# A change to a kernel

A Trainium2 kernel in raw Bass for eight cores. Each change is traced through the code before it is run; then its result is given, and at the end why.

## The inputs

From the reference program:

~~~python
kernel_name = 'mk_lm_tower_d2_tok_ids2048_r4_9e42ef'
~~~

The reference program's inputs, by name, type and shape, before any split over the cores:

~~~text
x: int32 [4, 512]
L0_tok_ts_w: float32 [129]
L0_tok_pos_w: float32 [1023]
L0_attn_wq_a: float32 [384, 512]
L0_attn_q_norm_w: float32 [384]
L0_attn_wq_b: float32 [3072, 384]
L0_attn_wkv_a: float32 [192, 512]
L0_attn_kv_norm_w: float32 [128]
L0_attn_wkv_b: float32 [4096, 128]
L0_attn_wo: float32 [512, 2048]
L0_ffn_w_gate_up: float32 [2816, 512]
L0_ffn_w_down: float32 [512, 1408]
L1_attn_wq: float32 [512, 512]
L1_attn_wk: float32 [512, 256]
L1_attn_wv: float32 [512, 256]
L1_attn_wo: float32 [512, 512]
L1_ffn_c_fc: float32 [512, 2048]
L1_ffn_c_proj: float32 [512, 2048]
~~~

## The kernel

This version passes the check below. Parts that the changes do not touch are left out, as marked.

~~~python
from contextlib import ExitStack
import numpy as np
import concourse.bass as bass
from concourse import mybir
F32 = mybir.dt.float32
F32R = mybir.dt.float32r
BF16 = mybir.dt.bfloat16
I32 = mybir.dt.int32
ALU = mybir.AluOpType
ACT = mybir.ActivationFunctionType
AX = mybir.AxisListType.X
P = 128
NCORES = 8
S = 512
D = 512
TT = S // P
NT = TT
KT = D // P
QT = TT // 2
NH = 16
LORA = 128
QLORA = 384
QK = QLORA // P
ROPE = 64
QKV0 = QLORA + LORA + ROPE
SCALE0 = float(LORA + ROPE) ** -0.5
# ... lines 27 to 30 left out
PAIRS, HALVES, HALF = NH // 2, NH, S // 2
# ... lines 32 to 40 left out
C_ROPEQ, C_ALL = C_N, C_N + 2 * S
def constants(half):
# ... lines 43 to 46 left out
    pos = np.arange(S, dtype=np.float32)
    inv = (1.0 / 10000.0 ** (np.arange(0, ROPE, 2, dtype=np.float32) / ROPE)).astype(np.float32)
    ang = (pos[:, None] * inv[None, :]).astype(np.float32)
    cos, sin = np.cos(ang), np.sin(ang)
    c[:, C_ROPEQ:C_ROPEQ + S] = np.concatenate([cos] * 4, 1).T
    c[:, C_ROPEQ + S:C_ALL] = np.concatenate([sin, -sin] * 2, 1).T
    k = np.concatenate([cos, cos, -sin, sin], 1).reshape(TT, P, 2 * ROPE)
    c[:, C_ROPEK:C_ROPEK + TT * 2 * ROPE] = k.transpose(1, 0, 2).reshape(P, -1)
# ... lines 55 to 57 left out
    t = np.concatenate([np.repeat(cos, 2, 1), np.stack([-sin, sin], -1).reshape(S, HD)], 1)
# ... lines 59 to 65 left out
def small_rows(ts_w, q_norm_w, kv_norm_w, following):
# ... lines 67 to 69 left out
    c[:, S_QN:S_QN + QK] = q_norm_w.reshape(QK, P).T
# ... lines 71 to 73 left out
    c[:, S_EXT:S_EXT + NT * 4] = np.concatenate([following.reshape(NT * 4, 32).T] * 4, 0).view(np.float32)
    return c
def tower_kernel(nc, a, out):
    ctx = ExitStack()
    with ctx:
        def sb(name, shape, dt=F32, c=ctx, side="left"):
            return c.enter_context(nc.sbuf_tensor(name, shape, dt, side=side))
# ... lines 81 to 88 left out
        PS = ctx.enter_context(nc.psum_tensor("PS", [P, 8, 512], F32))
        H = sb("H", [P, NT, D])
        CST = sb("CST", [P, C_N])
# ... lines 92 to 96 left out
        LNS = sb("LNS", [P, 9, NT])
# ... lines 98 to 102 left out
        TSC, QNW, KVW = SML[:, S_TS:S_TS + PASSES], SML[:, S_QN:S_QN + QK], SML[:, S_KV:S_KV + 1]
        EXT = SML[:, S_EXT:S_EXT + NT * 4].bitcast(I32)
        GRP, ID32 = SML[:, S_GRP:S_GRP + 1], SML[:, S_ID32:S_ID32 + 32]
        QNS = sb("QNS", [P, QK], F32)
# ... lines 107 to 112 left out
        def barrier(eng, clears=False):
# ... lines 114 to 123 left out
        wqk_scr = nc.dram_tensor("wqk_scr", [NH, P, QK, LORA], F32, kind="Internal").ap()
        TOK = sb("TOK", [P, NT, D])
# ... lines 126 to 128 left out
        WVO = sb("WVO", [P, NH - NT, D], c=arena_w)
        def head_out_weights(h):
            if TOK_HEAD <= h < TOK_HEAD + NT:
                return TOK[:, h - TOK_HEAD, :]
            return WVO[:, h if h < TOK_HEAD else h - NT, :]
# ... lines 134 to 137 left out
        WQKE = sb("WQKE", [P, 2, QK, LORA], F32, arena_l, "right")
        WA = sb("WA", [P, KT, QKV0], F32, arena_l, "right")
        QH, QLO, CH_, CLO, KH, KLO, VH, VLO, NOP = 0, 3, 6, 7, 8, 9, 10, 11, 12
        arena_h = ExitStack()
        OPS = sb("OPS", [P, NOP, S], F32R, arena_h)
        WQ = sb("WQ", [P, 2, QK, P], F32, arena_h)
        WH = sb("WH", [P, 2, QK, P], F32R, arena_h)
        WL = sb("WL", [P, 2, QK, P], F32R, arena_h)
        WR = sb("WR", [P, 2, QK, P], F32, arena_h)
        WRH = sb("WRH", [P, 2, QK, P], F32R, arena_h)
        WRL = sb("WRL", [P, 2, QK, P], F32R, arena_h)
        TRIG = sb("TRIG", [P, 2, S], F32, arena_h)
        PARTS = 2
        SPAN = 4 * S // PARTS
        with ExitStack() as ar:
            XB = sb("XB", [P, S], I32, ar)
            EXTF = sb("EXTF", [P, NT * 4], F32, ar)
            BITS = sb("BITS", [P, 2, 4 * S], I32, ar)
            EXB = sb("EXB", [P, 2, 4 * S], BF16, ar)
            MSK = sb("MSK", [P, PASSES, 4 * S], BF16, ar)
            POSW = sb("POSW", [P, S + D - P], F32, ar)
# ... lines 159 to 165 left out
            SSQ = sb("SSQ", [P, NT, 2], F32, ar)
            MSQ = sb("MSQ", [P, NT, 2], F32, ar)
            RMS = sb("RMS", [P, NT, 2], F32, ar)
            KR = sb("KR", [P, 2, 2, ROPE], F32, ar)
            QL = sb("QL", [P, 2, QLORA], F32, ar)
            CN = sb("CN", [P, 2, LORA], F32, ar)
            KP = sb("KP", [P, 2, 2 * ROPE], F32, ar)
# ... lines 173 to 176 left out
        mask_used = early_sem("mask_used"); h_ready = early_sem("h_ready")
# ... lines 178 to 189 left out
        trig_loaded = sem("trig_loaded"); rh_ready = sem("rh_ready"); rl_ready = sem("rl_ready"); qn_ps = sem("qn_ps")
        wh_ready = sem("wh_ready"); wl_ready = sem("wl_ready"); qp_ps = sem("qp_ps")
        QK_BANK, VO_BANK, RAW_BANK, ROPE_BANK, TURN_BANK0, XT_BANK0 = 2, 3, 4, 5, 6, 7
        HIS, LOS = QK + 3, QK + 2
        RAW_Q, RAW_C = PS[:, RAW_BANK, 0:QLORA], PS[:, RAW_BANK, QLORA:QLORA + LORA]
        RAW_K, KP_TURNED = PS[:, ROPE_BANK, 0:ROPE], PS[:, ROPE_BANK, P:2 * P]
# ... lines 196 to 215 left out
        def split_weights(eng, h):
# ... lines 217 to 220 left out
            eng.tensor_scalar(WH[:, u, :, :], WQ[:, u, :, :], 1.0, 1.0, ALU.mult, ALU.mult).then_inc(wh_ready, 1)
            eng.wait_ge(wh_ready, h + 1)
            eng.tensor_tensor(WL[:, u, :, :], WQ[:, u, :, :], WH[:, u, :, :].bitcast(F32), ALU.subtract)\
               .then_inc(wl_ready, 1)
        def split_rope_weights(eng, p):
            u = p % 2
            eng.wait_ge(wr_loaded[u], 16 * (p // 2 + 1))
            if p >= 2:
                eng.wait_ge(qp_ps, 2 * p - 2)
            eng.tensor_scalar(WRH[:, u, :, :], WR[:, u, :, :], 1.0, 1.0, ALU.mult, ALU.mult).then_inc(rh_ready, 1)
            eng.wait_ge(rh_ready, p + 1)
            eng.tensor_tensor(WRL[:, u, :, :], WR[:, u, :, :], WRH[:, u, :, :].bitcast(F32), ALU.subtract)\
               .then_inc(rl_ready, 1)
        def e_sync(eng):
# ... lines 235 to 237 left out
            eng.dma_start(POSW[:, :], bass.AP(a["pos_w"].tensor, 0, [[1, P], [1, S + D - P]])).then_inc(s_pos, 16)
            eng.dma_start(CST[:, :], a["consts"][:, 0:C_N]).then_inc(s_const, 16)
            w_load(eng, 3)
            eng.dma_start(WA[:, :, :], a["waT"].rearrange("(k p) n -> p k n", p=P)).then_inc(s_wa, 16)
            for h in range(NH):
                w_store(eng, h)
                if h + W0_AHEAD < NH:
                    w_load(eng, h + W0_AHEAD)
                if h == 6:
                    for p in range(2):
                        rope_weights(eng, p)
                if h == 8:
                    for u in range(2):
                        eng.wait_ge(wqk_out[u], 16)
                        head_weights(eng, u, u)
                    eng.dma_start(TRIG[:, :, :], a["consts"][:, C_ROPEQ:].rearrange("p (r n) -> p r n", r=2))\
                       .then_inc(trig_loaded, 16)
            eng.wait_ge(trig_loaded, 16)
        def e_pool(eng):
            eng.memset(NHALF[:, :], -0.5).then_inc(s_pre, 1)
            eng.memset(ONES[:, :], 1.0).then_inc(s_pre, 1)
            def value_low(n):
                eng.wait_ge(hi_ready, HIS * (n + 1))
                f = OPS[:, :, n * P:(n + 1) * P]
                eng.tensor_tensor(f[:, VLO, :], CN[:, n % 2, :], f[:, VH, :].bitcast(F32), ALU.subtract).then_inc(vlo_ready, 1)
            def rstd(n):
                eng.wait_ge(ln_var_ready, n + 1)
                eng.tensor_tensor(LNS[:, LRSTD, n:n + 1], LNS[:, LSQ, n:n + 1], NHALF[:, 0:1], ALU.pow).then_inc(ln_ready, 1)
            def rms(n):
                eng.wait_ge(ssq_ready, 2 * n + 2)
                eng.tensor_scalar(MSQ[:, n, :], SSQ[:, n, :], 1e-6, 1.0, ALU.add, ALU.mult).then_inc(msq_ready, 1)
                eng.wait_ge(msq_ready, n + 1)
                eng.tensor_tensor(RMS[:, n, :], MSQ[:, n, :], NHALF[:, 0:2], ALU.pow).then_inc(rms_ready, 1)
            rstd(0)
            rstd(1)
            rms(0)
            value_low(0)
            rstd(2)
# ... lines 276 to 283 stand in the diff
            for h in range(2):
                split_weights(eng, h)
            value_low(3)
        def e_act(eng):
            def exponent(n):
                if n >= 2:
                    eng.wait_ge(mask_ready, (n - 1) * PASSES)
# ... lines 291 to 293 left out
            def weights(*heads):
                for h in heads:
                    u = h % 2
                    eng.wait_ge(wqk_ps, h + 1)
                    if h >= 2:
                        eng.wait_ge(wqk_out[u], 16 * (h // 2))
                    eng.activation(flat(WQKE[:, u, :, :]), PS[:, QK_BANK, 0:QLORA], ACT.Copy).then_inc(wqk_sb, 1)
                    eng.wait_ge(wvo_ps, h + 1)
                    eng.activation(head_out_weights(h), PS[:, VO_BANK, :], ACT.Copy, scale=KVW).then_inc(wvo_sb, 1)
            def xnt(n):
# ... lines 304 to 306 left out
                eng.activation(flat(XNT[:, n % 2, :, :]), PS[:, XT_BANK0, :], ACT.Copy).then_inc(xt_ready, 1)
# ... lines 308 to 313 left out
            def latents(n):
# ... lines 315 to 318 left out
                eng.activation(CN[:, n % 2, :], RAW_C, ACT.Copy, scale=RMS[:, n, 0:1]).then_inc(latent_ready, 1)
                eng.activation(QL[:, n % 2, :], RAW_Q, ACT.Copy, scale=RMS[:, n, 1:2]).then_inc(latent_ready, 1)
            def high(n):
                f = OPS[:, :, n * P:(n + 1) * P]
                eng.wait_ge(kt_ps, n + 1)
                eng.activation(f[:, KH, :], KP_TURNED, ACT.Copy).then_inc(hi_ready, 1)
                for k in range(QK):
                    eng.activation(f[:, QH + k, :], PS[:, TURN_BANK0, k * P:(k + 1) * P], ACT.Copy, scale=QNS[:, k:k + 1])\
                       .then_inc(hi_ready, 1)
                eng.activation(f[:, CH_, :], C_TURNED, ACT.Copy, scale=KVW).then_inc(hi_ready, 1)
                eng.activation(f[:, VH, :], CN[:, n % 2, :], ACT.Copy).then_inc(hi_ready, 1)
            eng.dma_start(XB[:, :], a["x"].to_broadcast([P, S])).then_inc(s_ids, 16)
            exponent(0)
            weights(0)
            exponent(1)
            weights(1)
            weights(2)
            exponent(2)
            weights(3)
            weights(4)
# ... lines 339 to 342 left out
            weights(5)
# ... lines 344 to 346 left out
            weights(6)
            squares(1)
            latents(1)
            weights(7)
            high(1)
            xnt(2)
            weights(8, 9)
            squares(2)
            latents(2)
            xnt(3)
# ... lines 357 to 362 stand in the diff
            weights(14)
            high(3)
            weights(15)
        def e_dve(eng):
            def table_parts():
                k = 0
                for part in range(3):
# ... lines 370 to 375 left out
                    if part < 2:
                        eng.tensor_tensor(TSR[:, part, :], src, TSF[:, part, :], ALU.subtract).then_inc(s_tab, 1)
# ... lines 378 to 382 left out
            def expo(n):
                if n >= 2:
                    eng.wait_ge(exb_ready, PARTS * (n - 1))
                for r in range(4):
                    eng.tensor_scalar(BITS[:, n % 2, r * S:(r + 1) * S].bitcast(F32), XB[:, :], EXTF[:, 4 * n + r:4 * n + r + 1],
                                      None, ALU.subtract).then_inc(diff_ready, 1)
# ... lines 389 to 392 left out
            def masks(n, q0, q1):
                for q in range(q0, q1):
# ... lines 395 to 398 left out
                    eng.tensor_scalar(MSK[:, q, :], EXB[:, n % 2, :], GRP, float(BPP * q),
                                      ALU.subtract, ALU.is_equal).then_inc(mask_ready, 1)
            def add_pos(n):
# ... lines 402 to 404 left out
                eng.tensor_tensor(H[:, n, :], PS[:, n % 2, :], POSW[:, n * P:n * P + D], ALU.add).then_inc(h_ready, 1)
            def moments(n):
                eng.wait_ge(h_ready, n + 1)
# ... lines 408 to 411 left out
                eng.tensor_scalar(LNS[:, LSQ, n:n + 1], MV[:, n, 1:2], 1e-5, None, ALU.add).then_inc(ln_var_ready, 1)
            def norm(n):
# ... lines 414 to 416 left out
                eng.tensor_scalar(XN[:, n % 2, :], H[:, n, :], MV[:, n, 0:1], LNS[:, LRSTD, n:n + 1], ALU.subtract, ALU.mult)\
                   .then_inc(xn_ready, 1)
            def rope_key(n):
# ... lines 420 to 425 left out
                ropek = CST[:, C_ROPEK + n * 2 * ROPE:C_ROPEK + (n + 1) * 2 * ROPE]
                eng.tensor_tensor(KR[:, u, 0, :], RAW_K, ropek[:, 0:ROPE], ALU.mult).then_inc(kr_done, 1)
                eng.tensor_tensor(KR[:, u, 1, 0:32], RAW_K[:, 32:64], ropek[:, ROPE:ROPE + 32], ALU.mult).then_inc(kr_done, 1)
                eng.tensor_tensor(KR[:, u, 1, 32:64], RAW_K[:, 0:32], ropek[:, ROPE + 32:2 * ROPE], ALU.mult).then_inc(kr_done, 1)
                eng.wait_ge(kr_done, n * 3 + 3)
                for r in range(2):
                    eng.tensor_tensor(KP[:, u, r * ROPE:(r + 1) * ROPE], KR[:, u, 0, :], KR[:, u, 1, :],
                                      ALU.add).then_inc(kp_ready, 1)
            def low(n):
                f = OPS[:, :, n * P:(n + 1) * P]
                eng.wait_ge(hi_ready, HIS * n + 1)
                eng.tensor_tensor(f[:, KLO, :], KP_TURNED, f[:, KH, :].bitcast(F32), ALU.subtract).then_inc(lo_ready, 1)
                eng.wait_ge(hi_ready, HIS * n + QK + 2)
                for k in range(QK):
                    eng.scalar_tensor_tensor(f[:, QLO + k, :], PS[:, TURN_BANK0, k * P:(k + 1) * P], QNS[:, k:k + 1],
                                             f[:, QH + k, :].bitcast(F32), ALU.mult, ALU.subtract).then_inc(lo_ready, 1)
                eng.scalar_tensor_tensor(f[:, CLO, :], C_TURNED, KVW, f[:, CH_, :].bitcast(F32),
                                         ALU.mult, ALU.subtract).then_inc(lo_ready, 1)
# ... lines 444 to 476 left out
            moments(2)
            masks(3, 4, 6)
            norm(2)
            masks(3, 6, PASSES)
            rope_key(1)
            low(1)
            add_pos(3)
# ... lines 484 to 490 stand in the diff
            def weights(*heads):
                for h in heads:
                    u = h % W0_AHEAD
                    eng.wait_ge(w_loaded[u], 48 * (h // W0_AHEAD) + 48)
                    if h:
                        eng.wait_ge(wqk_sb, h)
                    for k in range(QK):
                        mm = eng.matmul(PS[:, QK_BANK, k * P:(k + 1) * P], WQN[:, u, k * P:(k + 1) * P], WKV[:, u, 0, :],
                                        start=True, stop=True)
                    mm.then_inc(wqk_ps, 1)
                    if h:
                        eng.wait_ge(wvo_sb, h)
                    eng.matmul(PS[:, VO_BANK, :], WKV[:, u, 1, :], WOT[:, u, :], start=True, stop=True).then_inc(wvo_ps, 1)
            def buckets(n, q0, q1):
                for q in range(q0, q1):
                    eng.wait_ge(mask_ready, n * PASSES + q + 1)
                    if q == 0 and n >= 2:
                        eng.wait_ge(h_ready, n - 1)
                    for part in range(3):
                        for r in range(4):
                            mm = eng.matmul(PS[32 * r:32 * r + 32, n % 2, :], TAB[:, part, q, :],
                                            MSK[:, q, r * S:(r + 1) * S],
# ... lines 513 to 536 left out
            def turn(n):
# ... lines 538 to 544 left out
                for k in range(QK):
                    mm = eng.transpose(PS[:, TURN_BANK0, k * P:(k + 1) * P], QL[:, u, k * P:(k + 1) * P], ident)
                mm.then_inc(kt_ps, 1)
            weights(0)
# ... lines 549 to 551 left out
            weights(1)
            buckets(0, 3, PASSES)
            weights(2)
            buckets(1, 0, 2)
            weights(3)
            buckets(1, 2, PASSES)
            xt(0)
            weights(4)
# ... lines 560 to 564 left out
            weights(5)
# ... lines 566 to 568 left out
            weights(6)
            for k in range(KT):
                buckets(3, k, k + 1)
                raw(1, k)
            weights(7)
            buckets(3, KT, PASSES)
            turn(1)
            xt(2)
# ... lines 577 to 583 stand in the diff
            weights(13, 14)
            turn(3)
            weights(15)
        arena_l.close()
        def pipeline(step, lag):
            for n in range(NT + lag):
                step(n, n % 2, lambda d: 0 <= n + d < NT)
# ... lines 591 to 611 left out
        def ring_load(eng, i):
# ... lines 613 to 616 left out
            elif i < NATURAL:
                t, c = divmod(i - T1, 2)
                src = a["w_down"].rearrange("(p t) k -> t p k", p=P)[t][:, c * CUT:(c + 1) * CUT]
            elif i < NATURAL + KT * 4:
                k, c = divmod(i - NATURAL, 4)
# ... lines 622 to 634 left out
        def sum_load(eng, i):
# ... lines 636 to 638 left out
            if i < SUMS // 2:
                k, c = divmod(i, FF // D)
# ... lines 641 to 684 left out
        def piece_rows(i):
            j = i - NATURAL
            if j < KT * 4:
                k, c = divmod(j, 4)
# ... lines 689 to 696 left out
        def weight_round(eng, i):
            eng.wait_ge(fw_mul, i - NATURAL + 1)
            eng.tensor_scalar(piece_rows(i)[1], FW[:, i % RING, 0:ring_cols(i)], MAGIC, MAGIC, ALU.add, ALU.subtract)\
# ... lines 700 to 702 left out
                return range(0)
            return range(NATURAL + MULS * (h - MULS_AT), NATURAL + MULS * (h + 1 - MULS_AT))
        def weight_dve(eng, h, j):
            if h < SCALE_AT:
                weight_peak(eng, PEAKS * h + j)
            elif h == SCALE_AT and j == 0:
                weight_scales(eng)
# ... lines 710 to 720 stand in the diff
            PR = sb("PR", [P, TT, S], F32, ar)
            PTH = sb("PTH", [P, TT, S], F32R, ar)
            PTL = sb("PTL", [P, TT, S], F32R, ar)
            OTH = sb("OTH", [P, 2, S], F32R, ar)
            OTL = sb("OTL", [P, 2, S], F32R, ar)
            VOH = sb("VOH", [P, 2, D], F32R, ar)
            VOL = sb("VOL", [P, 2, D], F32R, ar)
# ... lines 728 to 741 left out
        def piece_load(eng, i):
# ... lines 743 to 745 left out
            if i < PIECES // 2:
                k, c = divmod(i, 2)
# ... lines 748 to 753 left out
        def mean_dve(eng):
            eng.wait_ge(mean_ps, 1)
            sums = PS[:, 4, 0:SUMS].rearrange("p (w i) -> p w i", w=2)
            eng.tensor_reduce(WSUM[:, :], sums, AX, ALU.add).then_inc(mean_ready, 1)
# ... lines 758 to 761 left out
        def piece_round(eng, i):
# ... lines 763 to 766 left out
            eng.tensor_scalar(w, w, WSC[:, scale:scale + 1], MAGIC, ALU.mult, ALU.add).then_inc(piece_rounded, 1)
# ... lines 768 to 771 left out
        def piece_out(eng, i):
# ... lines 773 to 778 left out
            eng.activation(q, GW[:, i % GRING, :], ACT.Copy, bias=-MAGIC).then_inc(piece_used, 1)
        qn_hi = sem("qn_hi"); qp_prod = sem("qp_prod"); qp_sum = sem("qp_sum"); qp_hi = sem("qp_hi")
        qn_ready = sem("qn_ready"); qp_ready = sem("qp_ready")
# ... lines 782 to 786 left out
        SB, PTB, QB = 4, 6, 7
        HALF_AHEAD, ROTATIONS = 3, 5
        def tile_at(u, i):
            return (SB + 1 - u, 0) if i == 2 else (SB + u, P if i == 1 else 0)
        def rope_psum(j):
            return PS[:, 1 + j if j < HALF_AHEAD else QB, 0:HALF]
        def halves_by(h):
            return min(HALVES, HALF_AHEAD + h)
        def rope_stack(j, e):
            p, i = divmod(j, 2)
            return QPS[:, 2 * (p % 2) + e, i * HALF:(i + 1) * HALF]
        def rows_of(e):
            return slice(e * ROPE, (e + 1) * ROPE)
        def out_part(part):
# ... lines 801 to 806 stand in the diff
            eng.tensor_tensor(VOL[:, u, :], head_out_weights(h), VOH[:, u, :].bitcast(F32), ALU.subtract).then_inc(ready, 1)
        def a_sync(eng):
            for h in range(NH):
                if h == 2:
                    for u in range(2):
                        eng.wait_ge(wqk_out[u], 16 * (NH // 2))
                if h >= 2:
                    eng.wait_ge(wl_ready, h - 1)
                    head_weights(eng, h % 2, h)
                if h % 2 == 0 and h // 2 + 2 < PAIRS:
                    eng.wait_ge(rl_ready, h // 2 + 1)
# ... lines 818 to 820 left out
        def a_pool(eng):
# ... lines 822 to 825 left out
            for h in range(NH):
# ... lines 827 to 833 left out
                    split_weights(eng, h + 2)
                if h % 2 == 0 and h // 2 + 2 < PAIRS:
                    split_rope_weights(eng, h // 2 + 2)
            for n in range(2):
                rstd_pool(eng, n, MV, f_moments_ready, f_var_ready, f_rstd_ready)
                fx_norm_pool(eng, n)
        def a_dve(eng):
# ... lines 841 to 863 stand in the diff
                eng.tensor_reduce(NMX[:, u, i:i + 1], PS[:, bank, col:col + (i + 1) * P], AX, ALU.max, negate=True)\
                   .then_inc(max_ready, 1)
            def tile_recip(h, u, i):
                eng.wait_ge(p_ready, h * TT + i + 1)
                eng.reciprocal(RSUM[:, u, i:i + 1], SUM[:, u, i:i + 1]).then_inc(rs_ready, 1)
            def turned_low(h, u, i):
                eng.wait_ge(pt_hi, h * 3 + i)
                if i == 1:
                    eng.tensor_tensor(PTL[:, 0, 0:P], PS[:, PTB, 0:P], PTH[:, 0, 0:P].bitcast(F32), ALU.subtract)
                col = P if i == 1 else 0
                eng.tensor_tensor(PTL[:, 0:i + 1, i * P:(i + 1) * P],
                                  PS[:, PTB, col:col + (i + 1) * P].rearrange("p (k q) -> p k q", q=P),
                                  PTH[:, 0:i + 1, i * P:(i + 1) * P].bitcast(F32), ALU.subtract).then_inc(pt_ready, 1)
            def head_out(h, u, part=None):
# ... lines 878 to 894 stand in the diff
                tile_recip(h, u, 1)
                tile_recip(h, u, 2)
                if h:
                    head_out(h - 1, 1 - u)
                weight_dve(eng, h, 1)
# ... lines 900 to 922 stand in the diff
            for t in range(2):
                attention_residual(eng, t)
            head_out(NH - 1, 1, 1)
            for i in head_muls(NH - 1):
                weight_round(eng, i)
            fx_dve(eng, 0)
        def a_act(eng):
# ... lines 930 to 939 stand in the diff
                    eng.activation(PTH[:, 0, 0:P], PS[:, PTB, 0:P], ACT.Copy)
                col = P if i == 1 else 0
                eng.activation(PTH[:, 0:i + 1, i * P:(i + 1) * P],
                               PS[:, PTB, col:col + (i + 1) * P].rearrange("p (k q) -> p k q", q=P), ACT.Copy).then_inc(pt_hi, 1)
            def tile_exp(h, u, i):
                bank, col = tile_at(u, i)
                if i == 0 and h:
                    eng.wait_ge(pt_ps, h * 3)
                eng.wait_ge(max_ready, h * TT + max(i, 1) + 1)
                eng.activation(PR[:, i, 0:(i + 1) * P], PS[:, bank, col:col + (i + 1) * P], ACT.Exp,
                               bias=NMX[:, u, i:i + 1], accum_out=SUM[:, u, i:i + 1]).then_inc(p_ready, 1)
            def weights_high(h, u):
                eng.activation(VOH[:, u, :], head_out_weights(h), ACT.Copy).then_inc(vo_hi, 1)
            def out_high(h, u, part=None):
# ... lines 954 to 962 stand in the diff
                tile_exp(h, u, 1)
                tile_exp(h, u, 2)
# ... lines 965 to 976 stand in the diff
                    out_high(h, u, 0)
                for i in pieces[:1]:
# ... lines 979 to 1007 stand in the diff
                if i == 1:
                    eng.wait_ge(qn_ready, h + 1)
                    if h:
                        eng.wait_ge(p_ready, h * TT - 1)
                elif i == 2:
                    if h:
                        eng.wait_ge(p_ready, h * TT)
                else:
                    eng.wait_ge(p_ready, h * TT + 2)
                for r in ((0, 1) if i == 1 else (i,)):
                    w = (r + 1) * P
# ... lines 1019 to 1025 stand in the diff
                    mm = eng.matmul(o[:, t], IDB[:, :], MASKB[:, :], start=False, stop=True)
                mm.then_inc(s_ps, 1)
            def turn(h, u, i):
                eng.wait_ge(pn_ready, h * TT + i + 1)
                if 3 * h + i > 1:
                    eng.wait_ge(pt_ready, h * 3 + i - 1)
                if i == 1:
                    eng.transpose(PS[:, PTB, 0:P], PR[:, 0, 0:P], ident)
                col = P if i == 1 else 0
                for k in range(i + 1):
                    mm = eng.transpose(PS[:, PTB, col + k * P:col + (k + 1) * P], PR[:, i, k * P:(k + 1) * P], ident)
                mm.then_inc(pt_ps, 1)
            def values(h, part=None):
                tokens = out_part(part)
                eng.wait_ge(pt_ready, h * 3 + (1 if part == 0 else 3))
                eng.wait_ge(qp_prod, ROTATIONS * halves_by(h + 1))
# ... lines 1042 to 1048 stand in the diff
                eng.wait_ge(ot_ready, out_count(h, part))
# ... lines 1050 to 1064 stand in the diff
                if h:
                    values(h - 1)
                scores(h, u, 3)
                turn(h, u, 1)
                if more:
                    if h:
                        eng.wait_ge(ot_ready, h)
                    query_latent(h + 1, 1 - u)
                if h:
                    project(h - 1, 1 - u, (0, 1))
# ... lines 1075 to 1081 stand in the diff
                    values(h, 0)
                turn(h, u, 3)
                if more:
                    scores(h + 1, 1 - u, 1)
            project(NH - 1, 1, (0, 1), 0)
            values(NH - 1, 1)
            project(NH - 1, 1, (2, 3), 1)
# ... lines 1089 to 1091 left out
        KT1 = sb("KT1", [P, KVH, S], F32R)
# ... lines 1093 to 1095 left out
        KST = sb("KST", [P, NT, 6], F32)
        KMV = sb("KMV", [P, NT, 2], F32)
# ... lines 1098 to 1102 left out
        with ExitStack() as ar:
            FXT = sb("FXT", [P, NT, KT, P], BF16, ar)
# ... lines 1105 to 1131 left out
        def rstd_pool(eng, n, moments, s_moments, s_v, s_rstd, rows=(LSQ, LRSTD, LNM)):
            sq, rs, nm = (LNS[:, r, n:n + 1] for r in rows)
            eng.wait_ge(s_moments, 2 * n + 2)
            eng.tensor_scalar(sq, moments[:, n, 1:2], 1e-5, 1.0, ALU.add, ALU.mult).then_inc(s_v, 1)
# ... lines 1136 to 1142 left out
        def attention_residual(eng, t):
            eng.wait_ge(w_done, t + 1)
            eng.tensor_tensor(H[:, t, :], PS[:, t, :], H[:, t, :], ALU.add).then_inc(res_done, 1)
            eng.wait_ge(res_done, t + 1)
            moments_dve(eng, t, H, STAT, MV, f_moments_ready)
        def fx_norm_pool(eng, n):
            eng.wait_ge(f_rstd_ready, n + 1)
            eng.tensor_scalar(FXN[:, n, :], H[:, n, :], LNS[:, LNM, n:n + 1], LNS[:, LRSTD, n:n + 1], ALU.add, ALU.mult)\
               .then_inc(f_normed, 1)
        def fx_round_pool(eng, n):
            eng.wait_ge(f_step_ready, 2 * n + 2)
            eng.tensor_scalar(FXN[:, n, :], FXN[:, n, :], LNS[:, LRX, n:n + 1], MAGIC, ALU.mult, ALU.add).then_inc(f_rounded, 1)
        def fx_act(eng, n):
            eng.wait_ge(f_turned_ps, n + 1)
            eng.activation(flat(FXT[:, n, :, :]), PS[:, 0, :], ACT.Copy, bias=-MAGIC).then_inc(f_turned, 1)
# ... lines 1158 to 1188 left out
        def key_low_dve(eng, n):
            eng.wait_ge(k_high, n + 1)
            k = STKK[:, :, :, :].rearrange("p h (x y) d -> p h x y d", y=2)
            for x in range(2):
                eng.tensor_tensor(k[:, :, x, 1, :], KS[:, :].rearrange("p (h d) -> p h d", d=HD),
                                  k[:, :, x, 0, :].bitcast(F32), ALU.subtract).then_inc(k_low, 1)
        def own_tokens_dve(eng):
            own, other = CST[:, C_OWN:C_OWN + 1], CST[:, C_OWN + 1:C_OWN + 2]
            eng.wait_ge(k_turned, NT)
            eng.tensor_scalar(QXT[:, :, :, :], BXT[:, QT:, :, :], other, None, ALU.mult).then_inc(q_own_ready, 1)
            eng.wait_ge(q_own_ready, 1)
            eng.scalar_tensor_tensor(QXT[:, :, :, :], BXT[:, 0:QT, :, :], own, QXT[:, :, :, :], ALU.mult, ALU.add)\
               .then_inc(q_own_ready, 1)
        def key_sum_pool(eng, n):
# ... lines 1203 to 1205 left out
            eng.tensor_tensor(KS[:, :], KA[:, :], KB[:, :], ALU.add).then_inc(k_rotated, 1)
        def key_norm_pool(eng, n):
# ... lines 1208 to 1210 left out
            eng.tensor_scalar(BXN[:, n % 2, :], H[:, n, :], LNS[:, KNM, n:n + 1], LNS[:, KRSTD, n:n + 1],
                              ALU.add, ALU.mult).then_inc(k_normed, 1)
        def key_inputs_act(eng, n):
            eng.wait_ge(k_turned_ps, n + 1)
            eng.activation(flat(BXT[:, n, :, :]), PS[:, KEY_BANK[n], :], ACT.Copy).then_inc(k_turned, 1)
        def key_values_act(eng, n):
            eng.wait_ge(k_rotations, 3 * n + 3)
            eng.activation(VB[:, n, :, 0:HD], PS[:, KEY_BANK[n], KC:].rearrange("p (h d) -> p h d", d=HD), ACT.Copy).then_inc(k_values_ready, 1)
        def key_high_act(eng, n):
# ... lines 1220 to 1224 left out
            eng.activation(k[:, :, :, 0, :], src.unsqueeze(2).to_broadcast([P, KVH, 2, HD]), ACT.Copy).then_inc(k_high, 1)
        def key_turned_act(eng, n):
            for c in range(KVH // 4):
                eng.wait_ge(k_stack_ps, 2 * n + c + 1)
                eng.activation(KT1[:, 4 * c:4 * c + 4, n * P:(n + 1) * P],
                               PS[:, KTB[c], :].rearrange("p (g q) -> p g q", q=P), ACT.Copy).then_inc(k_stacked, 1)
        def key_inputs_pe(eng, n):
            eng.wait_ge(k_normed, n + 1)
            if n == 0:
                eng.wait_ge(f_turned, NT)
# ... lines 1235 to 1247 left out
        def key_turn_pe(eng, n):
            eng.wait_ge(k_low, 2 * n + 2)
            eng.wait_ge(f_hidden_turned, HTURNS * (NT if n else 2))
# ... lines 1251 to 1257 left out
        def query_products_pe(eng, t):
            eng.wait_ge(q_own_ready, 2)
            eng.wait_ge(f_up_scaled, NT * 3)
# ... lines 1261 to 1268 left out
        def f_dve(eng):
# ... lines 1270 to 1281 left out
            def hidden(n, u):
# ... lines 1283 to 1293 left out
                eng.tensor_scalar(HR[:, u, :], HM[:, u, :], FS[:, u, V_RH:V_RH + 1], MAGIC, ALU.mult, ALU.add)\
                   .then_inc(f_hidden_rounded, 1)
            def residual(n, u):
# ... lines 1297 to 1300 left out
                eng.tensor_tensor(H[:, n, :], H[:, n, :], FO[:, :], ALU.add).then_inc(f_out_added, 1)
# ... lines 1302 to 1307 left out
            def step(n, u, on):
                last = n == NT
# ... lines 1310 to 1332 left out
        def f_pool(eng):
# ... lines 1334 to 1348 left out
            def step(n, u, on):
# ... lines 1350 to 1353 left out
                for i in (n - 2, n - 1) if n == NT else (n - 2,) if on(-2) else ():
# ... lines 1355 to 1363 left out
        def f_act(eng):
# ... lines 1365 to 1371 left out
            def hidden_turned(n, u, *pieces):
                if n >= 2:
                    eng.wait_ge(f_down_ps, n - 1)
                for c in pieces:
                    k0, k1 = 4 * c, min(4 * c + 4, IT)
                    eng.wait_ge(f_hidden_ps, HTURNS * n + c + 1)
                    eng.activation(flat(HT[:, u, k0:k1, :]), PS[:, HT_BANK[c], 0:(k1 - k0) * P], ACT.Copy, bias=-MAGIC)\
# ... lines 1379 to 1382 left out
            def step(n, u, on):
                last = n == NT
# ... lines 1385 to 1408 left out
        def f_pe(eng):
# ... lines 1410 to 1443 left out
            def step(n, u, on):
                last = n == NT
# ... lines 1446 to 1476 left out
        with ExitStack() as ar:
# ... lines 1478 to 1482 left out
            PE1 = sb("PE1", [P, 3, 2, S], F32, ar)
            PT1 = sb("PT1", [P, 3, 2, S], F32, ar)
# ... lines 1485 to 1509 left out
        def b_dve(eng):
# ... lines 1511 to 1524 left out
            def query_sum(t):
                eng.wait_ge(b_rotations, 3 * t + 3)
                eng.tensor_tensor(RS[:, t, :], RA, RB, ALU.add).then_inc(b_rotated, 1)
            def low(t, g):
                eng.wait_ge(b_high, 2 * t + g + 1)
                h = slice(g * NH // 2, (g + 1) * NH // 2)
                r = RS[:, t, :].rearrange("p (h d) -> p h d", d=HD)[:, h, :]
                eng.tensor_tensor(STK[:, h, 2:4, :], r.unsqueeze(2).to_broadcast([P, NH // 2, 2, HD]),
                                  STK[:, h, 0:2, :].bitcast(F32), ALU.subtract).then_inc(b_low, 1)
            def own_rows():
                eng.wait_ge(own_rows_ready, 1)
                eng.scalar_tensor_tensor(HP, H[:, QT:, :], CST[:, C_OWN + 1:C_OWN + 2], HP, ALU.mult, ALU.add)\
# ... lines 1537 to 1558 left out
            def norm_out(m):
                hp, t = divmod(m, QT)
# ... lines 1561 to 1581 left out
        def b_act(eng):
            def high(t, g):
# ... lines 1584 to 1586 left out
                h = slice(g * NH // 2, (g + 1) * NH // 2)
                r = RS[:, t, :].rearrange("p (h d) -> p h d", d=HD)[:, h, :]
                eng.activation(STK[:, h, 0:2, :], r.unsqueeze(2).to_broadcast([P, NH // 2, 2, HD]), ACT.Copy).then_inc(b_high, 1)
            def stacks(t, g):
                for c in range(QCHUNKS // 2 * g, QCHUNKS // 2 * (g + 1)):
                    i = QCHUNKS * t + c
                    eng.wait_ge(b_stack_ps, i + 1)
                    eng.activation(QT1[:, 4 * c:4 * c + 4, t * P:(t + 1) * P],
                                   PS[:, 5 + i % 3, :].rearrange("p (g q) -> p g q", q=P), ACT.Copy).then_inc(b_stacked, 1)
            key_inputs_act(eng, 3)
            eng.activation(HP, H[:, 0:QT, :], ACT.Copy, scale=CST[:, C_OWN:C_OWN + 1]).then_inc(own_rows_ready, 1)
# ... lines 1598 to 1618 left out
            def turned(m):
# ... lines 1620 to 1622 left out
                eng.activation(PT1[:, m % 3, 1, :], PS[:, 5, :], ACT.Copy).then_inc(b_turned1, 1)
# ... lines 1624 to 1630 left out
            for t in range(QT):
                eng.wait_ge(b_out_ps, t + 1)
                eng.activation(flat(AOT[:, t % 2, :, :]), PS[:, 4 + t, :], ACT.Copy).then_inc(b_out_turned, 1)
# ... lines 1634 to 1638 left out
        def b_pe(eng):
# ... lines 1640 to 1657 left out
            eng.wait_ge(k_stacked, 2 * NT)
# ... lines 1659 to 1661 left out
            eng.wait_ge(k_stacked, 2 * NT)
            eng.wait_ge(k_rotations, 3 * NT)
            eng.wait_ge(k_values_ready, NT)
            eng.wait_ge(mean_ready, 1)
            eng.wait_ge(b_rotations, 3 * QT)
            def scores(m):
                hp, t = divmod(m, QT)
# ... lines 1669 to 1683 left out
            def values(m):
                hp, t = divmod(m, QT)
# ... lines 1686 to 1734 left out
        def g_dve(eng):
            def residual(t):
                eng.wait_ge(b_project_ps, t + 1)
                eng.tensor_tensor(prow(t), PS[:, OUT_BANK[t], :], prow(t), ALU.add).then_inc(b_residual_added, 1)
# ... lines 1739 to 1741 left out
            def norm(n):
                eng.wait_ge(g_rstd_ready, n + 1)
                eng.tensor_scalar(GXN[:, n, :], prow(n), GMV[:, n, 0:1], LNS[:, LRSTD, n:n + 1],
                                  ALU.subtract, ALU.mult).then_inc(g_normed, 1)
            def low(n):
                eng.wait_ge(g_high, n + 1)
                eng.tensor_tensor(GXL[:, n, :], PS[:, XT_BANK[n], :], GXH[:, n, :].bitcast(F32), ALU.subtract).then_inc(g_low, 1)
# ... lines 1749 to 1754 left out
            def rounded(n, c):
                eng.wait_ge(g_square_ready, CHUNKS * n + c + 1)
                q = slice(c * 512, (c + 1) * 512)
                eng.tensor_scalar(GQ[:, n, q], GR1[:, n, q], MAGIC, MAGIC, ALU.add, ALU.subtract).then_inc(g_steps_ready, 1)
# ... lines 1759 to 1762 left out
            def fin(n):
                eng.wait_ge(g_scale_parts, 4 * n + 4)
                eng.wait_ge(g_down_ps, n + 1)
                eng.scalar_tensor_tensor(prow(n), PS[:, PROJ_BANK[n], :], GV[:, n, G_ST:G_ST + 1], prow(n), ALU.mult, ALU.add)\
# ... lines 1767 to 1809 left out
        def g_act(eng):
            def high(n):
                eng.wait_ge(g_turned_ps, n + 1)
                eng.activation(GXH[:, n, :], PS[:, XT_BANK[n], :], ACT.Copy).then_inc(g_high, 1)
# ... lines 1814 to 1821 left out
            def turned(c):
                eng.wait_ge(g_steps_ps, c + 1)
                dst, src = turned_copy(0, c)
                eng.activation(dst, src, ACT.Copy).then_inc(g_steps_turned[0], 1)
# ... lines 1826 to 1960 left out
def layouts(inputs):
# ... lines 1962 to 1971 left out
    wpe = np.asarray(inputs["L0_attn_wq_b"]).reshape(NH, LORA + ROPE, QLORA)[:, LORA:]
    g["wpe"] = np.ascontiguousarray(wpe.reshape(NH // 2, 2 * ROPE, QLORA).transpose(0, 2, 1))
# ... lines 1974 to 1981 left out
    for core in range(NCORES):
        own = dict(g)
        seq = x[core // 2]
        own["consts"] = constants(core % 2)
# ... lines 1986 to 1989 left out
def kernel(**inputs):
# ... lines 1991 to 2002 left out
    return rows.reshape(NCORES // 2, S, D)
~~~

## The check

Each version is built for the chip and then run in the instruction-level simulator with its race detector on. The run must end, and the outputs must be finite and agree with the reference within bounds. A version can fail by a data race, a semaphore race, a deadlock, NaN or inf, wrong values, a read of memory that it has not written, or a refusal by the build. The simulator fills memory that was never written with NaN and refuses most reads of bytes that still belong to an earlier tile.

## Change 1, to the kernel above

~~~diff
--- before.py
+++ after.py
@@ -276,8 +276,8 @@
             rms(1)
             value_low(1)
             rstd(3)
+            split_rope_weights(eng, 0)
             rms(2)
-            split_rope_weights(eng, 0)
             value_low(2)
             split_rope_weights(eng, 1)
             rms(3)
@@ -357,6 +357,7 @@
             weights(10, 11)
             high(2)
             weights(12)
+            rope_high(eng, 0)
             squares(3)
             weights(13)
             latents(3)
@@ -484,7 +485,9 @@
             moments(3)
             norm(3)
             rope_key(2)
+            rope(eng, 0)
             low(2)
+            rope_low(eng, 0)
             rope_key(3)
             low(3)
         def e_pe(eng):
@@ -577,7 +580,10 @@
             weights(8, 9)
             raw(2, *range(KT))
             xt(3)
-            weights(10, 11)
+            weights(10)
+            eng.wait_ge(h_ready, NT)
+            query_rope(eng, 0)
+            weights(11)
             turn(2)
             weights(12)
             raw(3, *range(KT))
@@ -710,11 +716,11 @@
             elif h > MULS_AT and j < MULS:
                 weight_round(eng, head_muls(h - 1)[j])
         with ExitStack() as ar:
-            QNH = sb("QNH", [P, 2, S], F32R, ar)
-            QNL = sb("QNL", [P, 2, S], F32R, ar)
             QPC = sb("QPC", [P, HALF], F32, ar)
             QPF = sb("QPF", [P, HALF], F32, ar)
             QPS = sb("QPS", [P, 4, S], F32R, ar)
+            QNH = sb("QNH", [P, 2, S], F32R, ar)
+            QNL = sb("QNL", [P, 2, S], F32R, ar)
             NMX = sb("NMX", [P, 2, TT], F32, ar)
             SUM = sb("SUM", [P, 2, TT], F32, ar)
             RSUM = sb("RSUM", [P, 2, TT], F32, ar)
@@ -801,6 +807,39 @@
             return slice(0, S) if part is None else slice(part * HALF, (part + 1) * HALF)
         def out_count(h, part):
             return h + 1 + (part or 0)
+        def split_product(eng, out, lhs, rhs, start, stop, skip=False):
+            eng.matmul(out, lhs[0], rhs[0], start=start, stop=False, skip_group_check=skip)
+            eng.matmul(out, lhs[0], rhs[1], start=False, stop=False, skip_group_check=skip)
+            return eng.matmul(out, lhs[1], rhs[0], start=False, stop=stop, skip_group_check=skip)
+        def rope(eng, j):
+            q = slice((j % 2) * HALF, (j % 2 + 1) * HALF)
+            eng.wait_ge(qp_ps, j + 1)
+            if j:
+                eng.wait_ge(qp_ready, 2 * j)
+            eng.tensor_tensor(QPC[:, :], rope_psum(j), TRIG[:, 0, q], ALU.mult).then_inc(qp_prod, 1)
+            for r in range(0, P, ROPE // 2):
+                other = r ^ (ROPE // 2)
+                eng.tensor_tensor(QPF[other:other + ROPE // 2, :], rope_psum(j)[r:r + ROPE // 2, :],
+                                  TRIG[r:r + ROPE // 2, 1, q], ALU.mult).then_inc(qp_prod, 1)
+            eng.wait_ge(qp_prod, ROTATIONS * (j + 1))
+            eng.tensor_tensor(QPF[:, :], QPF[:, :], QPC[:, :], ALU.add).then_inc(qp_sum, 1)
+        def rope_low(eng, j):
+            eng.wait_ge(qp_hi, 2 * j + 2)
+            for e in range(2):
+                eng.tensor_tensor(rope_stack(j, e)[rows_of(1 - e), :], QPF[rows_of(e), :],
+                                  rope_stack(j, e)[rows_of(e), :].bitcast(F32), ALU.subtract).then_inc(qp_ready, 1)
+        def rope_high(eng, j):
+            eng.wait_ge(qp_sum, j + 1)
+            for e in range(2):
+                eng.activation(rope_stack(j, e)[rows_of(e), :], QPF[rows_of(e), :], ACT.Copy).then_inc(qp_hi, 1)
+        def query_rope(eng, j):
+            p, i = divmod(j, 2)
+            q = slice(i * HALF, (i + 1) * HALF)
+            eng.wait_ge(rl_ready, p + 1)
+            for k in range(QK):
+                mm = split_product(eng, rope_psum(j), (WRH[:, p % 2, k, :], WRL[:, p % 2, k, :]),
+                                   (OPS[:, QH + k, q], OPS[:, QLO + k, q]), k == 0, k == QK - 1)
+            mm.then_inc(qp_ps, 1)
         def weights_low(eng, h):
             u, (ready, count) = h % 2, vo_at(h)
             eng.wait_ge(vo_hi, h + 1)
@@ -841,23 +880,6 @@
             def query_low(h, u):
                 eng.wait_ge(qn_hi, h + 1)
                 eng.tensor_tensor(QNL[:, u, :], PS[:, QB, :], QNH[:, u, :].bitcast(F32), ALU.subtract).then_inc(qn_ready, 1)
-            def rope(j):
-                q = slice((j % 2) * HALF, (j % 2 + 1) * HALF)
-                eng.wait_ge(qp_ps, j + 1)
-                if j:
-                    eng.wait_ge(qp_ready, 2 * j)
-                eng.tensor_tensor(QPC[:, :], rope_psum(j), TRIG[:, 0, q], ALU.mult).then_inc(qp_prod, 1)
-                for r in range(0, P, ROPE // 2):
-                    other = r ^ (ROPE // 2)
-                    eng.tensor_tensor(QPF[other:other + ROPE // 2, :], rope_psum(j)[r:r + ROPE // 2, :],
-                                      TRIG[r:r + ROPE // 2, 1, q], ALU.mult).then_inc(qp_prod, 1)
-                eng.wait_ge(qp_prod, ROTATIONS * (j + 1))
-                eng.tensor_tensor(QPF[:, :], QPF[:, :], QPC[:, :], ALU.add).then_inc(qp_sum, 1)
-            def rope_low(j):
-                eng.wait_ge(qp_hi, 2 * j + 2)
-                for e in range(2):
-                    eng.tensor_tensor(rope_stack(j, e)[rows_of(1 - e), :], QPF[rows_of(e), :],
-                                      rope_stack(j, e)[rows_of(e), :].bitcast(F32), ALU.subtract).then_inc(qp_ready, 1)
             def tile_max(h, u, i):
                 bank, col = tile_at(u, i)
                 eng.wait_ge(s_ps, h * 3 + max(i, 1))
@@ -878,17 +900,13 @@
                 q = out_part(part)
                 eng.wait_ge(ot_hi, out_count(h, part))
                 eng.tensor_tensor(OTL[:, u, q], PS[:, QB, q], OTH[:, u, q].bitcast(F32), ALU.subtract).then_inc(ot_ready, 1)
-            rope(0)
-            rope_low(0)
             query_low(0, 0)
-            rope(1)
-            rope_low(1)
+            rope(eng, 1)
+            rope_low(eng, 1)
             tile_max(0, 0, 0)
             tile_max(0, 0, 1)
             for h in range(NH):
                 u, more = h % 2, h + 1 < NH
-                if h == 0:
-                    rope(2)
                 weight_dve(eng, h, 0)
                 tile_max(h, u, 2)
                 tile_recip(h, u, 0)
@@ -900,23 +918,25 @@
                 tile_max(h, u, 3)
                 tile_recip(h, u, 3)
                 weight_dve(eng, h, 2)
-                if h == 0:
-                    rope_low(2)
                 turned_low(h, u, 1)
                 if more:
                     query_low(h + 1, 1 - u)
+                if h == 0:
+                    rope(eng, HALF_AHEAD - 1)
                 if h >= VO_POOL:
                     weights_low(eng, h)
                 weight_dve(eng, h, 3)
+                if h == 0:
+                    rope_low(eng, HALF_AHEAD - 1)
                 turned_low(h, u, 2)
                 for j in range(halves_by(h), halves_by(h + 1)):
-                    rope(j)
+                    rope(eng, j)
                 weight_dve(eng, h, 4)
                 if not more:
                     head_out(h, u, 0)
                 turned_low(h, u, 3)
                 for j in range(halves_by(h), halves_by(h + 1)):
-                    rope_low(j)
+                    rope_low(eng, j)
                 if more:
                     tile_max(h + 1, 1 - u, 0)
                     tile_max(h + 1, 1 - u, 1)
@@ -930,10 +950,6 @@
             def query_high(h, u):
                 eng.wait_ge(qn_ps, h + 1)
                 eng.activation(QNH[:, u, :], PS[:, QB, :], ACT.Copy).then_inc(qn_hi, 1)
-            def rope_high(j):
-                eng.wait_ge(qp_sum, j + 1)
-                for e in range(2):
-                    eng.activation(rope_stack(j, e)[rows_of(e), :], QPF[rows_of(e), :], ACT.Copy).then_inc(qp_hi, 1)
             def turned_high(h, u, i):
                 eng.wait_ge(pt_ps, h * 3 + i)
                 if i == 1:
@@ -954,9 +970,8 @@
                 q = out_part(part)
                 eng.wait_ge(ot_ps, out_count(h, part))
                 eng.activation(OTH[:, u, q], PS[:, QB, q], ACT.Copy).then_inc(ot_hi, 1)
-            rope_high(0)
             query_high(0, 0)
-            rope_high(1)
+            rope_high(eng, 1)
             for h in range(NH):
                 u, more = h % 2, h + 1 < NH
                 tile_exp(h, u, 0)
@@ -965,12 +980,12 @@
                 if h:
                     out_high(h - 1, 1 - u)
                 tile_exp(h, u, TT - 1)
-                if h == 0:
-                    rope_high(2)
                 turned_high(h, u, 1)
                 if more:
                     query_high(h + 1, 1 - u)
                 weights_high(h, u)
+                if h == 0:
+                    rope_high(eng, HALF_AHEAD - 1)
                 pieces = head_sums(h)
                 turned_high(h, u, 2)
                 if not more:
@@ -979,29 +994,17 @@
                     sum_act(eng, i)
                 turned_high(h, u, 3)
                 for j in range(halves_by(h), halves_by(h + 1)):
-                    rope_high(j)
+                    rope_high(eng, j)
                 for i in pieces[1:]:
                     sum_act(eng, i)
             out_high(NH - 1, 1, 1)
         def a_pe(eng):
-            def split_product(out, lhs, rhs, start, stop, skip=False):
-                eng.matmul(out, lhs[0], rhs[0], start=start, stop=False, skip_group_check=skip)
-                eng.matmul(out, lhs[0], rhs[1], start=False, stop=False, skip_group_check=skip)
-                return eng.matmul(out, lhs[1], rhs[0], start=False, stop=stop, skip_group_check=skip)
             def query_latent(h, u):
                 eng.wait_ge(wl_ready, h + 1)
                 for k in range(QK):
-                    mm = split_product(PS[:, QB, :], (WH[:, u, k, :], WL[:, u, k, :]),
+                    mm = split_product(eng, PS[:, QB, :], (WH[:, u, k, :], WL[:, u, k, :]),
                                        (OPS[:, QH + k, :], OPS[:, QLO + k, :]), k == 0, k == QK - 1)
                 mm.then_inc(qn_ps, 1)
-            def query_rope(j):
-                p, i = divmod(j, 2)
-                q = slice(i * HALF, (i + 1) * HALF)
-                eng.wait_ge(rl_ready, p + 1)
-                for k in range(QK):
-                    mm = split_product(rope_psum(j), (WRH[:, p % 2, k, :], WRL[:, p % 2, k, :]),
-                                       (OPS[:, QH + k, q], OPS[:, QLO + k, q]), k == 0, k == QK - 1)
-                mm.then_inc(qp_ps, 1)
             def scores(h, u, i):
                 p, e = divmod(h, 2)
                 eng.wait_ge(qp_ready, 2 * (2 * p + (1 if i == 1 else 2)))
@@ -1019,7 +1022,7 @@
                     t = slice(r * P, w)
                     bank, col = tile_at(u, r)
                     o = PS[:, bank, col:col + w]
-                    split_product(o, (QNH[:, u, t], QNL[:, u, t]), (OPS[:, CH_, 0:w], OPS[:, CLO, 0:w]), True, False)
+                    split_product(eng, o, (QNH[:, u, t], QNL[:, u, t]), (OPS[:, CH_, 0:w], OPS[:, CLO, 0:w]), True, False)
                     stack = QPS[:, 2 * (p % 2) + e, t]
                     eng.matmul(o, stack, OPS[:, KH, 0:w], start=False, stop=False)
                     eng.matmul(o, stack, OPS[:, KLO, 0:w], start=False, stop=False)
@@ -1042,7 +1045,7 @@
                 tiles = range(tokens.stop // P)
                 for k in tiles:
                     q = slice(max(tokens.start, k * P), tokens.stop)
-                    mm = split_product(PS[:, QB, q], (OPS[:, VH, k * P:(k + 1) * P], OPS[:, VLO, k * P:(k + 1) * P]),
+                    mm = split_product(eng, PS[:, QB, q], (OPS[:, VH, k * P:(k + 1) * P], OPS[:, VLO, k * P:(k + 1) * P]),
                                        (PTH[:, k, q], PTL[:, k, q]), k == 0, k == tiles[-1])
                 mm.then_inc(ot_ps, 1)
             def project(h, u, tiles, part=None):
@@ -1050,15 +1053,14 @@
                 eng.wait_ge(*vo_at(h))
                 for t in tiles:
                     q = slice(t * P, (t + 1) * P)
-                    mm = split_product(PS[:, t, :], (OTH[:, u, q], OTL[:, u, q]), (VOH[:, u, :], VOL[:, u, :]),
+                    mm = split_product(eng, PS[:, t, :], (OTH[:, u, q], OTL[:, u, q]), (VOH[:, u, :], VOL[:, u, :]),
                                        h == 0, h == NH - 1, skip=True)
                     if h == NH - 1:
                         mm.then_inc(w_done, 1)
-            query_rope(0)
             query_latent(0, 0)
-            query_rope(1)
-            query_rope(2)
+            query_rope(eng, 1)
             scores(0, 0, 1)
+            query_rope(eng, 2)
             for h in range(NH):
                 u, more = h % 2, h + 1 < NH
                 scores(h, u, 2)
@@ -1075,7 +1077,7 @@
                 turn(h, u, 2)
                 for j in range(halves_by(h), halves_by(h + 1)):
                     eng.wait_ge(qn_ready, h + 2)
-                    query_rope(j)
+                    query_rope(eng, j)
                 if h:
                     project(h - 1, 1 - u, (2, 3))
                 if not more:
~~~

### Trace

1. Hunks in order.
- Pool: `split_rope_weights(eng, 0)` moves ahead of `rms(2)` (WR, WRH, WRL; wr_loaded, rh_ready, rl_ready).
- e_act: `rope_high(eng, 0)` added after `weights(12)` (QPF to QPS; qp_sum, qp_hi).
- e_dve: `rope(eng, 0)` added after `rope_key(2)`, and `rope_low(eng, 0)` after `low(2)` (PSUM bank 1, TRIG, QPC, QPF, QPS).
- e_pe: `weights(10)`, a wait `h_ready >= NT`, `query_rope(eng, 0)`, then `weights(11)`.
- Attention arena: QPC, QPF, QPS now come before QNH, QNL.
- Helpers hoisted: `split_product`, `rope`, `rope_low`, `rope_high`, `query_rope`, now taking `eng`.
- a_dve, a_act, a_pe: j=0 calls removed; j=2 calls moved later within head 0; other calls get the `eng` argument.

2. Are the hoisted names bound before use? `rope` uses `qp_prod`, `QPF` and `rope_psum`, all created after the text of `e_dve`. These are closures. `a_dve` likewise calls `attention_residual`, defined well below it, so phase bodies are evidently run after the definitions. The line that runs them is left out. Every printed `split_product` call has gained `eng`.

3. Pool order. `split_rope_weights(eng, 0)` waits `wr_loaded[0] >= 16`. Sync loads it at `h == 6`, after `w_store(eng, 6)` and `w_load(eng, 9)`. The ACT and PE work for head 6 stands before `latents(2)`, the consumer of `rms(2)`. Pool can therefore reach `rms(2)` without ACT having passed `latents(2)`. The preceding `rstd(3)` needs `moments(3)`, which depends on none of the added instructions. No cycle comes from this move.

4. PSUM bank of the early product. `rope_psum(0)` is `PS[:, 1, 0:HALF]`. Buckets use bank `n % 2`, so bank 1 serves n = 1 and 3. `buckets(3, KT, PASSES)` is earlier on PE, and its reader is `add_pos(3)`, which takes h_ready to 4. The PE waits `h_ready >= NT` = 4 before writing. QK_BANK 2, VO_BANK 3 and banks 4 to 7 are other banks. The skill on PSUM asks for guarding by bank, and this wait does that for bank 1.

5. Operands of `query_rope(eng, 0)`. With p=0, i=0, q = 0:256, it reads QH and QLO of token tiles 0 and 1. DVE runs `low(1)` before `add_pos(3)`. `low(1)` waits `hi_ready >= 6*1 + 5 = 11`, which covers all three QH copies of tile 1, and writes QLO. Since h_ready = 4 comes from a later DVE instruction on an in-order queue, both halves are there. WRH and WRL are covered by `eng.wait_ge(rl_ready, p + 1)` = 1, since the low part itself waits on rh_ready. That side closes.

6. Aliasing. If the attention arena starts where XB did, QPC plus QPF is 1024 + 1024 = 2048 bytes, exactly XB (512 x 4). QPS begins at 2048. The j=0 slices are [2048, 3072) and [4096, 5120), over EXTF [2048, 2112) and BITS slot 0 [2112, 10304). XB and EXTF are last read by DVE in `expo(3)`, before `add_pos(3)`, whose h_ready = 4 comes back to DVE through the PE's qp_ps, on which `rope(eng, 0)` waits before it writes. BITS slot 0 is last read by ACT in `exponent(2)`, well before `rope_high(eng, 0)`. The DVE mask work for n=2 follows the exb_ready of that exponent, by the evident purpose of the left-out lines. The old order would have put QNH and QNL there and QPS over live EXB and MSK; the reorder avoids that.

7. Could the new waits form a cycle? DVE `rope(eng, 0)` needs qp_ps 1, hence PE `weights(10)`. That needs wqk_sb 10 and wvo_sb 10, from ACT `weights(8, 9)`, which precede anything needing DVE's rope. Then `turn(2)` on PE needs `rope_key(2)`, placed before rope. ACT `high(2)` follows `turn(2)`. `low(2)` follows `high(2)`. ACT `weights(12)` needs PE `weights(12)`, which follows `turn(2)`. `rope_high(eng, 0)` then gives qp_hi = 2 for `rope_low(eng, 0)`. `rope_key(3)` comes after it and needs `raw(3)`, on PE after `weights(12)`. The chain drains.

8. Every other operand of `rope(eng, 0)`: it reads `TRIG[:, 0, q]` and `TRIG[r:r + ROPE // 2, 1, q]`. Who writes TRIG? `eng.dma_start(TRIG[:, :, :], a["consts"][:, C_ROPEQ:]...).then_inc(trig_loaded, 16)` on Sync at `h == 8`. Who waits? The one printed wait is `eng.wait_ge(trig_loaded, 16)`, the last line of `e_sync`. That served when the first rope ran in a_dve, after the end of the phase. Now the read is inside e_dve, before Sync has finished its loop to h = 15.

9. Does another chain cover the transfer? `rope` waits qp_ps 1, and for j=0 skips the qp_ready wait. qp_ps comes from PE after h_ready 4, rl_ready 1 and `weights(10)`. rl_ready 1 traces to wr_loaded[0], a different DMA issued at h=6. `weights(10)` traces to `w_load(eng, 10)`, issued at h=7, before the TRIG transfer at h=8. The DMA skill page says that completion is not FIFO per issuing engine and that only the full completion increment means that all data has landed. Here no edge even shows that the TRIG transfer was issued. Left-out parts of e_dve (444 to 476) are unseen; neither the added lines nor `rope` itself wait on trig_loaded.

10. Consequence: the DMA write of TRIG and five DVE reads of it (one full multiply, four row blocks) are unordered. Sync at h=8 waits for head 8's `wqk_sb` and for `wqk_out`, so in time the load may land shortly before or after the rope multiply. If late, the reads would also meet unwritten bytes, but the missing order exists on any schedule.

11. Attention side, briefly. `rope(eng, 1)` waits qp_ps 2 and qp_ready 2, the latter given by `rope_low(eng, 0)`'s two increments. `scores(0, 0, 1)` needs qp_ready 2, already met; `scores(0, 0, 2)` needs 4, from `rope_low(eng, 1)`. `query_rope(eng, 2)` writes bank 3 while scores sit in bank 4 (`tile_at(0, 1)` = (4, P)). `rope(eng, 2)` waits qp_ready 4. `values(0)` wants qp_prod 5*4 = 20: ropes 0 to 3 give 20. The `rope_psum(2)` reads precede the first projection into bank 3, through that same wait. Counts agree.

12. Weighing: space, counts, aliasing and cycles all close on printed lines. The TRIG read does not close, since its only wait belongs to Sync and comes later. The detector should report DVE against the TRIG DMA; reading unwritten TRIG bytes is the second possibility, dependent on timing. Forecast: a data race.

Verdict before the run: it fails with a data race (chance of passing: 8 in 100).

### Result

The version failed with a data race.

~~~text
RaceCondition: Single-core race (core 0)
READ(TRIG) without proper synchronization with prior op WRITE(TRIG) that updates trig_loaded to 16, but this READ only waited on trig_loaded >= 0. The prior op is SDMA packets on HWDGE queue of SP (qSPDynamicHW) engines 0,1,2,3,4,5,6,7,8,9,10,11,12,13,14,15 (#56 on engine 0).
Prior Instruction I-128 :  SP DMACopy out=[dt.float32@TRIG_set:[[1024, 128], [1, 1024]]] in=[dt.float32@in_consts_set+1282:[[2306, 128], [1, 1024]]] queue=qSPDynamicHW mode=Copy oob_is_err=True cce_op=AluOpType.bypass single_packet=False ant_dge_precooked=True  update:S[trig_loaded]+=16
Current Instruction I-2185 : DVE TensorTensor wait:S[qp_ps]>=1 out=[dt.float32@QPC_set:[[256, 128], [1, 256]]] in=[dt.float32@PS_set+512:[[4096, 128], [1, 256]], dt.float32@TRIG_set:[[1024, 128], [1, 256]]] op=AluOpType.mult  update:S[qp_prod]++1
~~~

## Why change 1 failed

Another version passed the same check. Against the failing version:

~~~diff
--- before.py
+++ after.py
@@ -246,13 +246,12 @@
                 if h == 6:
                     for p in range(2):
                         rope_weights(eng, p)
+                    eng.dma_start(TRIG[:, :, :], a["consts"][:, C_ROPEQ:].rearrange("p (r n) -> p r n", r=2))\
+                       .then_inc(trig_loaded, 16)
                 if h == 8:
                     for u in range(2):
                         eng.wait_ge(wqk_out[u], 16)
                         head_weights(eng, u, u)
-                    eng.dma_start(TRIG[:, :, :], a["consts"][:, C_ROPEQ:].rearrange("p (r n) -> p r n", r=2))\
-                       .then_inc(trig_loaded, 16)
-            eng.wait_ge(trig_loaded, 16)
         def e_pool(eng):
             eng.memset(NHALF[:, :], -0.5).then_inc(s_pre, 1)
             eng.memset(ONES[:, :], 1.0).then_inc(s_pre, 1)
@@ -485,6 +484,7 @@
             moments(3)
             norm(3)
             rope_key(2)
+            eng.wait_ge(trig_loaded, 16)
             rope(eng, 0)
             low(2)
             rope_low(eng, 0)
~~~

The message names the pair: the SP DMA that writes `TRIG` and adds 16 to `trig_loaded` (I-128), and the DVE multiply I-2185 that writes `QPC` and reads `TRIG`, having waited only on `trig_loaded >= 0`. That multiply is `eng.tensor_tensor(QPC[:, :], rope_psum(j), TRIG[:, 0, q], ALU.mult)` for j=0, which the change calls from `e_dve` with `rope(eng, 0)`.

Its wait is `qp_ps >= 1`. On the printed lines that count leads back to `h_ready`, `rl_ready` and `weights(10)`, none of which follows the `TRIG` transfer issued at `h == 8`. The one printed wait, `eng.wait_ge(trig_loaded, 16)`, ended `e_sync` and held Sync alone. In the passing kernel the first rope ran in `a_dve`, after that wait and likely a left-out barrier.

The repair's `eng.wait_ge(trig_loaded, 16)` directly before `rope(eng, 0)` cures the race, since it holds the reading engine for the full count. Moving the DMA to `h == 6` starts it earlier.

The deciding rule is the DMA skill page's: only the full 16 means all data has landed. A chip could be harmed too: a late transfer would give the multiplies stale `TRIG` bytes (not run).

The trace in hindsight. The forecast was right. Steps 8 and 9 decided it: the only wait was Sync's, and no other edge covers the transfer.

Step 3 says `w_load(eng, 9)` is issued at h=6, and step 9 puts `w_load(eng, 10)` "issued at h=7". Both take `W0_AHEAD` as 3, which is not printed. `w_load(eng, 3)` before the loop makes 4 likely, so load 10 goes out at h=6, still before h=8.

Step 6 says the old order put QPS over "live EXB and MSK". By its own layout QPS would span [10240, 18432) and EXB starts at 18496, so it would lie over BITS.

Steps 6 and 8 lean on left-out placement, waits and a barrier. The other version's pass supports steps 4, 5, 7 and 11 in the simulator only.

To carry over. When a change moves a consumer into an earlier phase, check every operand, constant tables loaded by DMA included, for a full-count wait that reaches the reading engine before the read. A wait on the issuing queue at the phase's end protects only what comes after that phase.
